# A change to a kernel

A Trainium2 kernel in raw Bass. Each change is traced through the code before it is run; then its result is given, and at the end why.

## The kernel

This version passes the check below. Parts that the changes do not touch are left out, as marked.

~~~python
from contextlib import ExitStack
import numpy as np
import concourse.bass as bass
from concourse import mybir
F32 = mybir.dt.float32
F32R = mybir.dt.float32r
BF16 = mybir.dt.bfloat16
I32 = mybir.dt.int32
ALU = mybir.AluOpType
ACT = mybir.ActivationFunctionType
AX = mybir.AxisListType
P = 128
BATCH, SEQ, H = 32, 64, 256
NH, HD = 16, 16
CC, CHD = 128, 8
INTER = 688
N_TOK = BATCH * SEQ
TILES = 2
GT = TILES * P
GROUPS = N_TOK // GT
HC = H // P
# ... lines 22 to 28 left out
N_TILES = N_TOK // P
N_SLOT = N_TILES + 1
N_BOTH = 4
RANK_EXPERT, RANK_END = 16, 25
N_SORT = N_TILES - N_BOTH
# ... lines 34 to 36 left out
NB = 8
N_IN = 4
NX = 3
NEG = -1.0e30
RG = 32
C_ID, C_H16, C_H8, C_CAUS, C_BLK, C_ROPE, C_IOTA, C_NEXT, C_UP, C_THR, C_END = np.cumsum(
    [0, P, 2, 4, SEQ, P, 2 * HD, 1, 1, P, N_SLOT]).tolist()
def shape_constants():
# ... lines 45 to 59 left out
    c[:, C_THR:C_THR + N_SLOT] = np.arange(N_SLOT) * P
    return c
def xattn_kernel(nc, d, out):
    ctx = ExitStack()
    with ctx:
# ... lines 65 to 74 left out
        for s in ("hi", "lo"):
            with nc.sbuf_tensor(f"over_gu_{s}", [P, N_TILES, H], F32) as rows:
                late_rows.append(rows)
            w_gu.append(sb(f"w_gu_{s}", [P, 2, HC, 2 * INTER], F32R))
        h3, out_rows = [[rows[:, i, :] for i in range(N_TILES)] for rows in late_rows]
# ... lines 80 to 82 left out
        h2_rows = nc.dram_tensor("h2_rows", (N_SLOT * P, H), F32, kind="Internal").ap()
        h3_rows = nc.dram_tensor("h3_rows", (N_SLOT * P, H), F32, kind="Internal").ap()
# ... lines 85 to 89 left out
        w_memT = sb("w_memT", [P, 2 * H])
        w_gate = sb("w_gate", [P, HC, H])
# ... lines 92 to 95 left out
        ident = cst[:, C_ID:C_ID + P]
# ... lines 97 to 106 left out
        slot_i = sb("slot_i", [P, N_TILES], I32)
        expert_i = sb("expert_i", [P, N_TILES], I32)
        slot_q = sb("slot_q", [P, N_TILES], I32)
        expert_q = sb("expert_q", [P, N_TILES], I32)
        tally = sb("tally", [P, 2, 2, N_TILES])
# ... lines 112 to 124 left out
        ss4 = sb("ss4", [P, NB])
        var4 = sb("var4", [P, NB])
        rstd4 = sb("rstd4", [P, NB])
# ... lines 128 to 132 left out
        E = [sb(f"E{t}", [P, NH * SEQ]) for t in range(TILES)]
# ... lines 134 to 143 left out
        mss = sb("mss", [P, 2])
        m_sqr = sb("m_sqr", [P, H])
        mvar = sb("mvar", [P, 2])
        mrh = sb("mrh", [P, 2])
        mrr = sb("mrr", [P, 2])
        th_all = sb("th", [P, 4 * P])
        th = [th_all[:, 2 * k * P:2 * (k + 1) * P] for k in range(2)]
        hid = sb("hid", [P, NJ * P])
        scr = [hid[:, 0:4 * P], th_all[:, :]]
        with nc.sbuf_tensor("raw", [P, 4, 3 * H], F32) as raw:
            pass
        hidT = [sb(f"hidT_{s}", [P, NJ, P], F32R) for s in ("hi", "lo")]
        xm = [sb(f"xm{k}", [P, H]) for k in range(NX)]
        ms = [[sb(f"ms{k}_{s}", [P, HC, P], F32R) for s in ("hi", "lo")] for k in range(2)]
        rk = [sb(f"rk{k}", [P, 2, N_TILES]) for k in range(5)]
        late = [sb(f"late{t}", [P, 6 * H]) for t in range(2)] + [over_qkv[:, k, :] for k in range(2)] + [over_att[:, k, :] for k in range(4)]
# ... lines 160 to 166 stand in the diff
        z = [late_piece(u, 4 * H, 5 * H) for u in range(NB)]
# ... lines 168 to 174 stand in the diff
        yz = [xyz[t][:, 1:3, :].rearrange("p b (a w) -> p (b a) w", w=P) for t in range(TILES)]
        X = [xy[t][:, 0, :] for t in range(TILES)]
        Y = [xy[t][:, 1, :] for t in range(TILES)]
        Z = [xyz[t][:, 2, :] for t in range(TILES)]
        B = [ctx.enter_context(nc.psum_tensor(f"b_ps{t}", [P, 512], F32)) for t in range(TILES)]
        L = [Z[0], Z[1], X[0], X[1], Y[0], Y[1], B[0][:, :], B[1][:, :]]
        def m_banks(m):
            if m in (N_SLOT - 3, N_SLOT - 2):
                return xy[m - (N_SLOT - 3)][:, 0, :], xy[m - (N_SLOT - 3)][:, 1, :]
            k = m if m < N_SLOT - 3 else N_SLOT - 3
            return B[k % 2][:, :], B[1 - k % 2][:, :]
        def m_before(m):
            return None if m in (0, N_SLOT - 3, N_SLOT - 2) else m - 1 if m < N_SLOT - 3 else N_SLOT - 4
        names = """ld_cst ld_pos ld_ln ld_wa ld_wb ld_x ld_xs sx ld_q0 ld_q1 ld_q2 st_q0 st_q1 ld_qkv0 ld_qkv1 ld_ca ld_cb ld_bias ld_norm
            wsplit_hi wsplit_lo  pos_step rope_ps rope_ready zeroed
            route_t_step route_t_ready small_ready cq_ready
            q_ss q_r qT_ps qx_hi qx_lo qk_ps qv_ps qa_out qb_out
            rope_a rope_b qr_ready kr_ready vb_ready q_ps k_ps qT_ready kTa_ready kT_ready sa_ps s_ps max_ready sub_ready exp_ready
            pT_psx pT_psy pT_readyx pT_ready pv_ps rec_ready att_ready attT_ps attT_hi attT_lo dense_ps h1a h1_ready ss1 r2
            h1T_ps h1T_ready cq_ps ckv_ps cvb_ready cqT_ready ckT_ready csa_ps cs_ps cmax csub cexp
# ... lines 195 to 201 stand in the diff
            return 2 * n + t + 1
        def add_turned(eng, t, part, done):
            cols = slice(part * H, (part + 1) * H)
            eng.tensor_tensor(qk[t][:, cols], E[t][:, cols], E[t][:, 2 * H + part * H:2 * H + (part + 1) * H], ALU.add).then_inc(done, 1)
        def expand(eng, t, kT_ps, heads, g0, g1, done):
            mask = cst[:, C_H16:C_H16 + 2] if heads == 2 else cst[:, C_H8:C_H8 + 4]
            shape = [P, g1 - g0, heads, SEQ]
            return eng.tensor_tensor(kT[t][:, g0 * heads * SEQ:g1 * heads * SEQ].rearrange("p (g h k) -> p g h k", g=g1 - g0, h=heads),
                                     kT_ps[:, g0 * SEQ:g1 * SEQ].rearrange("p (g k) -> p g k", g=g1 - g0).unsqueeze(2).to_broadcast(shape),
                                     mask.unsqueeze(1).unsqueeze(3).to_broadcast(shape), ALU.mult).then_inc(done, 1)
        def index(n, t):
            return TILES * n + t
        def late_set(n, t):
            return divmod(index(n, t), NB)[::-1]
        def q_first(s):
            return 2 * min(s, N_BOTH) + max(s - N_BOTH, 0)
# ... lines 218 to 258 left out
        for g, nm in enumerate(("gate", "up")):
# ... lines 260 to 263 left out
        N_GU = len(split)
# ... lines 265 to 279 left out
        ORDER = (
# ... lines 281 to 309 left out
            ("W1", dict(
# ... lines 311 to 314 left out
                act="""
# ... lines 316 to 319 left out
                    wsplit:15 q_out:20 cprobT:2 cscore:3 wsplit:16 wsplit:17 cprobT:3 cctxT:2 wsplit:18 rope:4 fold:0
# ... lines 321 to 330 left out
                pe="""
# ... lines 332 to 334 left out
                    q_v:19 q_qk:19 cscore_a:3 q_T:16 cscore:3 q_qk:20 q_v:20 cprobT:2 cpv:2 cprobT:3 cctxT:2 fold:0
                    cpv:3 cctxT:3 cdense:2 cdense:3""",
            )),
            ("W2", dict(
# ... lines 339 to 344 left out
                dve="""
                    qkT:4 qkT:5 score:4 miT:0 score:5 gu0:0 gu1:0 probT:4 probT:5 gu2:0 hT0:0 pv:4 pv:5 hT1:0 ctxT:4
                    dense:4 ctxT:5 miT:1 down:0 dense:5 gu0:1 cscore:4 gu1:1 cscore:5 gu2:1 cprobT:4 hT0:1 cprobT:5
                    hT1:1 cpv:4 rope:6 cpv:5 rope:7 cdense:4 down:1 cdense:5""",
                pool="""
                    m_sq:0 get:6 sort:2 sort:3 m_sq:1 get:7 dense:4 dense:5 rope:6 rope:7""",
                pe="""
                    qkT:4 qkT:5 score_a:4 score:4 score_a:5 miT:0 score:5 gu0:0 probT:4 gu1:0 probT:5 gu2:0 hT0:0 pv:4
                    pv:5 hT1:0 ctxT:4 ctxT:5 miT:1 dense:4 down:0 h1T:4 dense:5 cproj:4 gu0:1 cscore_a:4 h1T:5
                    cscore:4 cproj:5 gu1:1 cscore_a:5 cscore:5 gu2:1 cprobT:4 hT0:1 cprobT:5 hT1:1 cpv:4 cpv:5 cctxT:4
                    down:1 cctxT:5 cdense:4 cdense:5""",
            )),
            ("W3", dict(
# ... lines 358 to 363 left out
                dve="""
                    qkT:6 qkT:7 score:6 miT:2 score:7 gu0:2 gu1:2 probT:6 probT:7 gu2:2 hT0:2 pv:6 pv:7 hT1:2 ctxT:6
                    dense:6 ctxT:7 miT:3 down:2 dense:7 gu0:3 cscore:6 gu1:3 cscore:7 gu2:3 cprobT:6 hT0:3 cprobT:7
                    hT1:3 cpv:6 rope:8 cpv:7 rope:9 cdense:6 down:3 cdense:7""",
                pool="""
                    m_sq:2 get:8 sort:4 sort:5 m_sq:3 get:9 dense:6 dense:7 rope:8 rope:9""",
                pe="""
                    qkT:6 qkT:7 score_a:6 score:6 score_a:7 miT:2 score:7 gu0:2 probT:6 gu1:2 probT:7 gu2:2 hT0:2 pv:6
                    pv:7 hT1:2 ctxT:6 ctxT:7 miT:3 dense:6 down:2 h1T:6 dense:7 cproj:6 gu0:3 cscore_a:6 h1T:7
                    cscore:6 cproj:7 gu1:3 cscore_a:7 cscore:7 gu2:3 cprobT:6 hT0:3 cprobT:7 hT1:3 cpv:6 cpv:7 cctxT:6
                    down:3 cctxT:7 cdense:6 cdense:7""",
            )),
            ("W4", dict(
# ... lines 377 to 382 left out
                dve="""
                    qkT:8 qkT:9 score:8 miT:4 score:9 gu0:4 gu1:4 probT:8 probT:9 gu2:4 hT0:4 pv:8 pv:9 hT1:4 ctxT:8
                    dense:8 ctxT:9 miT:5 down:4 dense:9 gu0:5 cscore:8 gu1:5 cscore:9 gu2:5 cprobT:8 hT0:5 cprobT:9
                    hT1:5 cpv:8 rope:10 cpv:9 rope:11 cdense:8 down:5 cdense:9""",
                pool="""
                    m_sq:4 get:10 sort:6 sort:7 m_sq:5 get:11 dense:8 dense:9 rope:10 rope:11""",
                pe="""
                    qkT:8 qkT:9 score_a:8 score:8 score_a:9 miT:4 score:9 gu0:4 probT:8 gu1:4 probT:9 gu2:4 hT0:4 pv:8
                    pv:9 hT1:4 ctxT:8 ctxT:9 miT:5 dense:8 down:4 h1T:8 dense:9 cproj:8 gu0:5 cscore_a:8 h1T:9
                    cscore:8 cproj:9 gu1:5 cscore_a:9 cscore:9 gu2:5 cprobT:8 hT0:5 cprobT:9 hT1:5 cpv:8 cpv:9 cctxT:8
                    down:5 cctxT:9 cdense:8 cdense:9""",
            )),
            ("W5", dict(
# ... lines 396 to 401 left out
                dve="""
                    qkT:10 qkT:11 score:10 miT:6 score:11 gu0:6 gu1:6 probT:10 probT:11 gu2:6 hT0:6 pv:10 pv:11 hT1:6
                    ctxT:10 dense:10 ctxT:11 miT:7 down:6 dense:11 gu0:7 cscore:10 gu1:7 cscore:11 gu2:7 cprobT:10
                    hT0:7 cprobT:11 hT1:7 cpv:10 rope:12 cpv:11 rope:13 cdense:10 down:7 cdense:11""",
                pool="""
                    m_sq:6 get:12 sort:8 sort:9 m_sq:7 get:13 dense:10 dense:11 rope:12 rope:13""",
                pe="""
                    qkT:10 qkT:11 score_a:10 score:10 score_a:11 miT:6 score:11 gu0:6 probT:10 gu1:6 probT:11 gu2:6
                    hT0:6 pv:10 pv:11 hT1:6 ctxT:10 ctxT:11 miT:7 dense:10 down:6 h1T:10 dense:11 cproj:10 gu0:7
                    cscore_a:10 h1T:11 cscore:10 cproj:11 gu1:7 cscore_a:11 cscore:11 gu2:7 cprobT:10 hT0:7 cprobT:11
                    hT1:7 cpv:10 cpv:11 cctxT:10 down:7 cctxT:11 cdense:10 cdense:11""",
            )),
            ("W6", dict(
# ... lines 415 to 420 left out
                dve="""
                    qkT:12 qkT:13 score:12 miT:8 score:13 gu0:8 gu1:8 probT:12 probT:13 gu2:8 hT0:8 pv:12 pv:13 hT1:8
                    ctxT:12 dense:12 ctxT:13 miT:9 down:8 dense:13 gu0:9 cscore:12 gu1:9 cscore:13 gu2:9 cprobT:12
                    hT0:9 cprobT:13 hT1:9 cpv:12 rope:14 cpv:13 rope:15 cdense:12 down:9 cdense:13""",
                pool="""
                    m_sq:8 get:14 sort:10 sort:11 m_sq:9 get:15 dense:12 dense:13 rope:14 rope:15""",
                pe="""
                    qkT:12 qkT:13 score_a:12 score:12 score_a:13 miT:8 score:13 gu0:8 probT:12 gu1:8 probT:13 gu2:8
                    hT0:8 pv:12 pv:13 hT1:8 ctxT:12 ctxT:13 miT:9 dense:12 down:8 h1T:12 dense:13 cproj:12 gu0:9
                    cscore_a:12 h1T:13 cscore:12 cproj:13 gu1:9 cscore_a:13 cscore:13 gu2:9 cprobT:12 hT0:9 cprobT:13
                    hT1:9 cpv:12 cpv:13 cctxT:12 down:9 cctxT:13 cdense:12 cdense:13""",
            )),
            ("W7", dict(
# ... lines 434 to 439 left out
                dve="""
                    qkT:14 qkT:15 score:14 miT:10 score:15 probT:14 gu0:10 probT:15 gu1:10 pv:14 hT0:10 ctxT:14 gu2:10
                    pv:15 hT1:10 dense:14 ctxT:15 dense:15 down:10 miT:11 cscore:14 gu0:11 gu1:11 cprobT:14 cscore:15
                    gu2:11 hT0:11 cprobT:15 hT1:11 cpv:14 down:11 cpv:15 cdense:14 cdense:15""",
                pool="""
                    m_sq:10 sort:12 m_sq:11 dense:14 dense:15 sort:13""",
                pe="""
                    qkT:14 qkT:15 score_a:14 score:14 score_a:15 miT:10 score:15 gu0:10 probT:14 gu1:10 probT:15 pv:14
                    gu2:10 hT0:10 ctxT:14 pv:15 dense:14 hT1:10 down:10 h1T:14 ctxT:15 miT:11 cproj:14 dense:15
                    cscore_a:14 cscore:14 h1T:15 gu0:11 gu1:11 cproj:15 cprobT:14 cscore_a:15 cscore:15 gu2:11 hT0:11
                    cpv:14 cprobT:15 hT1:11 down:11 cctxT:14 cpv:15 cctxT:15 cdense:14 cdense:15""",
            )),
            ("MID", dict(
                sp="""
                    m_in:12 load_cb:0 m_in:14 m_in:13 m_out:12 m_in:15 m_out:13 m_in:16 m_out:14 m_out:15 m_out:16""",
                act="""
                    miT:12 m_sq:12 gu0:12 gu1:12 gu2:12 hT0:12 mem:0 mem:1 hT1:12 m_sq:13 miT:13 m_sq:14 gu0:13 gu1:13
                    miT:14 gu2:13 miT:15 hT0:13 hT1:13 gu0:14 gu1:14 hT0:14 m_sq:15 gu2:14 gu0:15 hT1:14 gu1:15
                    m_sq:16 miT:16 gu2:15 hT0:15 gu0:16 hT1:15 gu1:16 gu2:16 hT0:16 hT1:16 mem:2 mem:3 mem:4 mem:5
                    mem:6 mem:7""",
                dve="""
                    miT:12 gu0:12 gu1:12 gu2:12 hT0:12 hT1:12 down:12 miT:13 gu0:13 gu1:13 miT:14 gu2:13 miT:15 hT0:13
                    hT1:13 gu0:14 gu1:14 down:13 hT0:14 gu2:14 gu0:15 hT1:14 gu1:15 miT:16 gu2:15 hT0:15 down:14
                    gu0:16 gu1:16 hT1:15 gu2:16 hT0:16 down:15 hT1:16 down:16""",
                pool="""
                    sort:14 sort:15 m_sq:12 m_sq:13 m_sq:14 m_sq:15 m_sq:16""",
                pe="""
                    miT:12 gu0:12 gu1:12 gu2:12 hT0:12 mem:0 mem:1 hT1:12 down:12 miT:13 miT:14 gu0:13 gu1:13 gu2:13
                    gu0:14 miT:15 hT0:13 hT1:13 gu1:14 down:13 hT0:14 gu2:14 gu0:15 gu1:15 hT1:14 down:14 miT:16
                    gu2:15 hT0:15 gu0:16 hT1:15 gu1:16 gu2:16 down:15 hT0:16 hT1:16 mem:2 down:16 mem:3 mem:4 mem:5
                    mem:6 mem:7""",
            )),
            ("L1", dict(
                sp="""
# ... lines 474 to 487 stand in the diff
                    attnT:6 fuse:4 mscore:7 gate:5 mscore:8 fin:3 attnT:7 attnT:8 fin:4 fuse:5 mscore:9 mscore:10
                    attnT:9 attnT:10 fin:5 gate:6 fuse:6 gate:7 mscore:11 fin:6 fuse:7 attnT:11 gate:8 fin:7 mscore:12
                    fuse:8 attnT:12 gate:9 mscore:13 fuse:9 mscore:14 attnT:13 gate:10 attnT:14 fuse:10 fin:8 gate:11
                    mscore:15 fin:9 attnT:15 gate:12 fin:10 fuse:11 gate:13 fuse:12 fuse:13 gate:14 fin:11 fuse:14
                    gate:15 fin:12 fuse:15 fin:13 fin:14 fin:15""",
                pool="""
                    h3_in:0 h3_in:1 h3_in:2 h3_in:3 h3_in:4 h3_in:5 h3_in:6 h3_in:7 h3_in:8 fuse:0 h3_in:11 h3_in:12
# ... lines 495 to 507 stand in the diff
            for tag, order in ORDER:
                for name, i in [s.split(":") for s in (order if isinstance(order, str) else order.get(who, "")).split()]:
                    if name in steps:
                        steps[name](*divmod(int(i), TILES))
        block = ctx.enter_context(nc.Block())
        @block.sync
        def _(sp):
            def q_in(n, t):
                s = index(n, t)
                if s >= N_BOTH:
                    sp.wait_ge(S["sx"], 16 * N_SORT)
                if s >= len(xq):
                    sp.wait_ge(S["q_ss"], s + 1 - len(xq))
                    sp.wait_ge(S["qT_ps"], s + 1 - len(xq))
                sp.dma_start(xq[s % 3][:, :], sorted_rows(d["x"], s) if s < N_BOTH else sorted_rows(x_rows, s - N_BOTH)).then_inc(S[f"ld_q{s % 3}"], 16)
            def q_st(n, t):
# ... lines 524 to 540 left out
            def m_in(n, t):
                m = index(n, t)
                last = min(m + 1, N_TILES - 1)
                sp.wait_ge(S["sorted0"], 16 * (last // 2 + 1))
                sp.wait_ge(S["sorted1"], 16 * ((last + 1) // 2))
# ... lines 546 to 550 left out
            def m_out(n, t):
                m = index(n, t)
                sp.wait_ge(S["y_ready"], m + 1)
# ... lines 554 to 570 left out
            def load_wb(n, t):
                sp.dma_start(w_mem[:, :, :], d["W_mem"].rearrange("(c p) n -> p c n", p=P)).then_inc(S["ld_wb"], 16)
                sp.dma_start(w_gate2, d["W_gateT"][H:2 * H, :].rearrange("(c p) n -> p c n", p=P)).then_inc(S["ld_wb"], 16)
                sp.dma_start(w_memT[:, 0:H], d["W_memT"]).then_inc(S["ld_wb"], 16)
                sp.dma_start(w_gate[:, :, :], d["W_gateT"][0:H, :].rearrange("(c p) n -> p c n", p=P)).then_inc(S["ld_wb"], 16)
# ... lines 576 to 600 left out
            sp.wait_ge(stored, 16 * N_TILES)
        @block.scalar
        def _(act):
            def wsplit(n, t):
# ... lines 605 to 613 left out
                scale = ln[:, norm[0], norm[1]:norm[1] + 1] if norm else 2.0 if k >= N_GU else 1.0
                act.activation(hi, staged(k), ACT.Copy, scale=scale).then_inc(S["wsplit_hi"], 1)
            def square_sum(src, scratch, k, t, done):
                act.activation(scratch, src, ACT.Square, scale=((CHD if k == 1 else 1) / H) ** 0.5, accum_out=ss[:, k, t:t + 1]).then_inc(done, 1)
            def q_sq(n, t):
# ... lines 619 to 622 left out
                act.activation(q_sqr, xq[s % 3][:, :], ACT.Square, scale=H ** -0.5, accum_out=q_ss[:, s:s + 1]).then_inc(S["q_ss"], 1)
            def q_T(n, t):
# ... lines 625 to 629 left out
                act.activation(xs[s % 2][0][:, :, :], turn_bank(s).rearrange("p (c q) -> p c q", c=HC), ACT.Copy).then_inc(S["qx_hi"], 1)
            def q_out(n, t):
# ... lines 632 to 639 left out
                if s < N_BOTH:
                    qkv_free(act, s, False)
                    act.activation(qkv_t[s % 2][:, 0:2 * H], q_banks(r)[0], ACT.Copy, scale=q_part[:, 0, s:s + 1]).then_inc(S["qa_out"], 1)
                else:
                    if s >= N_BOTH + 2:
                        act.wait_ge(S[f"st_q{r % 2}"], 16 * ((s - N_BOTH) // 2))
                    act.activation(qrow[r % 2][:, 0:2 * H], q_banks(r)[0], ACT.Copy, scale=q_rstd[:, s:s + 1]).then_inc(S["qa_out"], 1)
            def rope_v(n, t):
# ... lines 648 to 653 left out
                for b in range(2):
                    rows = slice(b * SEQ, (b + 1) * SEQ)
                    for e in range(2):
                        act.activation(vb[t][e * SEQ:(e + 1) * SEQ, b, :, e, 0:HD], v[rows, :, e, :], ACT.Copy).then_inc(S["vb_ready"], 1)
            def qkT(n, t):
                act.wait_ge(S["q_ps"], tl(n, t))
                act.activation(qT[t][:, 0:2, :], Y[t][:, 0:H].rearrange("p (c q) -> p c q", c=HC), ACT.Copy).then_inc(S["qT_ready"], 1)
            def score(n, t):
                for b in range(2):
                    act.wait_ge(S["sub_ready"], half(n, t, b))
                    act.activation(E[t][:, b * 512:(b + 1) * 512], E[t][:, b * 512:(b + 1) * 512], ACT.Exp,
                                   scale=HD ** -0.5).then_inc(S["exp_ready"], 1)
            def probT(n, t):
                act.wait_ge(S["pT_psx"], tl(n, t))
                act.activation(pT[t][:, 0:4, :], X[t].rearrange("p (a q) -> p a q", a=4), ACT.Copy).then_inc(S["pT_readyx"], 1)
            def ctxT(n, t):
                act.wait_ge(S["attT_ps"], tl(n, t))
                act.activation(attT[t][0][:, :, :], Y[t][:, 0:H].rearrange("p (c q) -> p c q", c=HC), ACT.Copy).then_inc(S["attT_hi"], 1)
                act.wait_ge(S["ckT_ready"], tl(n, t))
                v = Z[t][:, P:P + CC].rearrange("p (a e k) -> p a e k", e=2, k=CHD)
                for b in range(2):
                    rows = slice(b * SEQ, (b + 1) * SEQ)
                    for e in range(2):
                        act.activation(vb[t][e * SEQ:(e + 1) * SEQ, b, :, e, HD - CHD:HD], v[rows, :, e, :], ACT.Copy).then_inc(S["cvb_ready"], 1)
# ... lines 678 to 680 left out
            def h1T_(n, t):
                act.wait_ge(S["h1T_ps"], tl(n, t))
                act.activation(h1T[t][:, :, :], Z[t][:, 0:H].rearrange("p (c q) -> p c q", c=HC), ACT.Copy).then_inc(S["h1T_ready"], 1)
            def cproj(n, t):
                act.wait_ge(S["cq_ps"], tl(n, t))
                act.activation(qT[t][:, 0, :], Y[t][:, 0:CC], ACT.Copy).then_inc(S["cqT_ready"], 1)
            def cscore(n, t):
                act.wait_ge(S["r2"], 2 * tl(n, t))
                for b in range(2):
                    act.wait_ge(S["csub"], half(n, t, b))
                    act.activation(E[t][:, b * 512:(b + 1) * 512], E[t][:, b * 512:(b + 1) * 512], ACT.Exp,
                                   scale=rstd[:, 1, t:t + 1]).then_inc(S["cexp"], 1)
            def cprobT(n, t):
                act.wait_ge(S["cpT_psx"], tl(n, t))
                act.activation(pT[t][:, 0:4, :], X[t].rearrange("p (a q) -> p a q", a=4), ACT.Copy).then_inc(S["cpT_readyx"], 1)
            def cctxT(n, t):
                act.wait_ge(S["cattT_ps"], tl(n, t))
                act.activation(cattT[t], Y[t][:, 0:CC], ACT.Copy).then_inc(S["cattT_ready"], 1)
            def m_sq(n, t):
# ... lines 700 to 703 left out
                act.activation(m_sqr[:, :], xm[m % NX][:, :], ACT.Square, scale=2.0 * H ** -0.5,
                               accum_out=mss[:, m % 2:m % 2 + 1]).then_inc(S["mss_ready"], 1)
            def miT(n, t):
# ... lines 707 to 710 left out
                act.activation(ms[m % 2][0][:, :, :], m_banks(m)[1][:, 0:H].rearrange("p (c q) -> p c q", c=HC), ACT.Copy).then_inc(S["m_hi"], 1)
            def gu(j):
                w = CHUNKS[j][1] - CHUNKS[j][0]
                def step(n, t):
                    m = index(n, t)
                    i = NC * m + j
                    act.wait_ge(S["gu_ps"], i + 1)
                    act.wait_ge(S["mr_step"], 3 * m + 3)
                    if i >= 2:
                        act.wait_ge(S["hid_ready"], i - 1)
                    act.activation(th[i % 2][:, 0:w], m_banks(m)[j % 2][:, 0:w], ACT.Tanh, scale=mrh[:, m % 2:m % 2 + 1]).then_inc(S["th_ready"], 1)
                return step
            def hT(part):
                j0, j1 = ((0, 4), (4, NJ))[part]
                def step(n, t):
                    m = index(n, t)
                    act.wait_ge(S["hT_ps"], 2 * m + part + 1)
                    if m:
                        act.wait_ge(S["down_ps"], m)
                    act.activation(hidT[0][:, j0:j1, :], m_banks(m)[1 - part][:, 0:(j1 - j0) * P].rearrange("p (j q) -> p j q", q=P),
                                   ACT.Copy).then_inc(S["hT_hi"], 1)
                return step
            def fold(n, t):
# ... lines 734 to 742 stand in the diff
                act.activation(h3T[u], L[u][:, 0:H].rearrange("p (c q) -> p c q", c=HC), ACT.Copy).then_inc(S["h3T_ready"], 1)
            def hw(n, t):
                u, turn = late_set(n, t)
                act.wait_ge(S["hw_ps"], tl(n, t))
                act.activation(hwT[u], L[u][:, 0:P], ACT.Copy, scale=H ** -0.5).then_inc(S["hw_ready"], 1)
            def mscore(n, t):
                u, turn = late_set(n, t)
                act.wait_ge(S["mmax"], tl(n, t))
                act.activation(mw[u], L[u][:, 0:P], ACT.Exp, bias=mm[:, u, 0:1], accum_out=mm[:, u, 1:2]).then_inc(S["mexp"], 1)
            def attnT(n, t):
# ... lines 753 to 758 stand in the diff
                act.activation(z[u], z[u], ACT.Tanh, scale=0.5).then_inc(S["tz_ready"], 1)
            def fuse(n, t):
                u, turn = late_set(n, t)
                act.wait_ge(S["fused_ready"], tl(n, t))
# ... lines 763 to 769 stand in the diff
                dve.wait_ge(S["ld_cst"], 32)
                dve.tensor_copy(ident_h[:, :], ident)
                dve.tensor_tensor(ident_q[:, :, :], ident[:, 0:SEQ].unsqueeze(1).to_broadcast([P, 2, SEQ]),
                                  ident[:, SEQ:P].unsqueeze(1).to_broadcast([P, 2, SEQ]), ALU.add)
                dve.tensor_copy(causal_h[:, :, :], cst[:, C_CAUS:C_CAUS + SEQ].unsqueeze(1).to_broadcast([P, 8, SEQ]))
                dve.tensor_copy(block_h[:, :], cst[:, C_BLK:C_BLK + P])
                dve.wait_ge(S["ld_pos"], 32)
                dve.tensor_copy(pos_f[0], pos_i).then_inc(S["pos_step"], 1)
                dve.wait_ge(S["pos_step"], 1)
                dve.tensor_scalar(pos_f[1], pos_f[0], 0.0, float(SEQ), ALU.is_lt, ALU.mult).then_inc(S["pos_step"], 1)
                dve.wait_ge(S["pos_step"], 2)
                dve.tensor_tensor(pos_f[2], pos_f[0], pos_f[1], ALU.add).then_inc(S["pos_step"], 1)
                dve.wait_ge(S["pos_step"], 3)
                dve.tensor_scalar(pos_f[0], pos_f[2], 0.0, float(SEQ - 1), ALU.max, ALU.min).then_inc(S["pos_step"], 1)
                dve.wait_ge(S["pos_step"], 4)
                dve.tensor_scalar(pos_f[1], pos_f[0], cst[0:SEQ, C_IOTA:C_IOTA + 1], None, ALU.is_equal).then_inc(S["pos_step"], 1)
            def table(n, t):
# ... lines 787 to 799 left out
            thr = cst[:, C_THR:C_THR + N_TILES]
# ... lines 801 to 868 left out
            def rank(n, t):
                dve.wait_ge(S["rank_ps"], 1)
                dve.tensor_copy(tally[:, :, :, :].rearrange("p s a i -> p (s a i)"), B[1][:, 0:4 * N_TILES]).then_inc(S["tally_ready"], 1)
# ... lines 872 to 877 left out
            def rank4(n, t):
                dve.wait_ge(S["rank_step"], RANK_END)
                place_in_expert(0, N_TILES, RANK_END)
            def rank5(n, t):
                slot_experts(0, N_TILES, RANK_END, expert_i)
            def rank6(n, t):
                token_slots(0, N_TILES, RANK_END, slot_i)
            def wsplit(n, t):
# ... lines 886 to 891 left out
                elif k >= N_GU:
# ... lines 893 to 1029 left out
            def hT(part):
                j0, j1 = ((0, 4), (4, NJ))[part]
                def step(n, t):
                    m = index(n, t)
                    dve.wait_ge(S["hT_hi"], 2 * m + part + 1)
                    dve.tensor_tensor(hidT[1][:, j0:j1, :], m_banks(m)[1 - part][:, 0:(j1 - j0) * P].rearrange("p (j q) -> p j q", q=P),
                                      hidT[0][:, j0:j1, :].bitcast(F32), ALU.subtract).then_inc(S["hT_lo"], 1)
                return step
            def down(n, t):
                m = index(n, t)
                dve.wait_ge(S["down_ps"], m + 1)
                dve.tensor_tensor(xm[m % NX][:, :], m_banks(m)[1][:, 0:H], xm[m % NX][:, :], ALU.add).then_inc(S["y_ready"], 1)
            def mscore(n, t):
                u, turn = late_set(n, t)
                dve.wait_ge(S["ms_ps"], tl(n, t))
                dve.tensor_reduce(mm[:, u, 0:1], L[u][:, 0:P], AX.X, ALU.max, negate=True).then_inc(S["mmax"], 1)
            def attnT(n, t):
                u, turn = late_set(n, t)
                dve.wait_ge(S["mexp"], tl(n, t))
                dve.reciprocal(mm[:, u, 2:3], mm[:, u, 1:2]).then_inc(S["mrec"], 1)
                dve.wait_ge(S["mrec"], 2 * tl(n, t) - 1)
                dve.tensor_scalar(mw[u], mw[u], mm[:, u, 2:3], None, ALU.mult).then_inc(S["mrec"], 1)
            def gate(n, t):
                u, turn = late_set(n, t)
                dve.wait_ge(S["gate_ps"], tl(n, t))
# ... lines 1055 to 1057 left out
                if turn:
                    dve.wait_ge(S["ss4"], tl(n, t) - NB)
                dve.tensor_tensor(z[u], L[u][:, H:2 * H], b_gate[:, :], ALU.add).then_inc(S["zb_ready"], 1)
            def fuse(n, t):
                i, (u, turn) = index(n, t), late_set(n, t)
                dve.wait_ge(S["tz_ready"], tl(n, t))
                dve.scalar_tensor_tensor(out=z[u], in0=z[u], scalar=1.0, in1=L[u][:, 0:H],
                                         op0=ALU.add, op1=ALU.mult).then_inc(S["gm_ready"], 1)
                dve.wait_ge(S["gm_ready"], tl(n, t))
                dve.tensor_tensor(h3[i], z[u], h3[i], ALU.add).then_inc(S["fused_ready"], 1)
            def fin(n, t):
                i, (u, turn) = index(n, t), late_set(n, t)
# ... lines 1070 to 1072 left out
            run("dve", dve, dict(pos=pos_step, table=table, route_t=route_t_step, wsplit=wsplit, q_T=q_T, q_out=q_out, rope=rope_q, qkT=qkT, score=score, probT=probT, pv=pv, ctxT=ctxT, dense=dense,
                          cscore=cscore, cprobT=cprobT, cpv=cpv, cdense=cdense, rank=rank, rank2=rank2, rank3=rank3, rank4=rank4, rank5=rank5, rank6=rank6, miT=miT, gu0=gu(0), gu1=gu(1), gu2=gu(2),
                          hT0=hT(0), hT1=hT(1), down=down,
                          mscore=mscore, attnT=attnT, gate=gate, fuse=fuse, fin=fin))
        @block.gpsimd
        def _(pool):
# ... lines 1079 to 1159 left out
            def h3_in(n, t):
                i = index(n, t)
                if i == 0:
                    for k in range(NX):
                        pool.wait_ge(S[f"st_m{k}"], 16 * ((N_SLOT + NX - 1 - k) // NX))
# ... lines 1165 to 1168 left out
            def fuse(n, t):
                u, turn = late_set(n, t)
# ... lines 1171 to 1174 left out
            run("pool", pool, dict(x_sort=x_sort, q_sq=q_sq, get=get, rope=rope_add, dense=dense, sort=sort, m_sq=m_sq, h3_in=h3_in, fuse=fuse))
        @block.tensor
        def _(pe):
# ... lines 1178 to 1188 left out
            def chosen(w, m):
                return w[:, bass.ds(expert[m], 1)] if m < N_TILES else w[:, 1:2]
# ... lines 1191 to 1194 left out
            def q_T(n, t):
# ... lines 1196 to 1209 left out
                for c in range(HC):
                    last = pe.transpose(turn_bank(s)[:, c * P:(c + 1) * P], xq[s % 3][:, c * P:(c + 1) * P], ident)
                last.then_inc(S["qT_ps"], 1)
            def x_product(r, o, a, b):
# ... lines 1214 to 1217 left out
                for c in range(HC):
                    last = split_product(o, [xs[s % 2][u][:, c, :] for u in range(2)],
                                         [q_chosen(w_qkv[u][:, :, c, a:b], r).rearrange("p a n -> p (a n)") for u in range(2)],
                                         start=(c == 0), stop=(c == HC - 1))
                return last
# ... lines 1223 to 1234 left out
            def qkT(n, t):
# ... lines 1236 to 1241 left out
                for c in range(HC):
                    last = pe.transpose(Z[t][:, c * P:(c + 1) * P], qk[t][:, H + c * P:H + (c + 1) * P], ident)
                last.then_inc(S["k_ps"], 1)
# ... lines 1245 to 1247 left out
                for c in range(HC):
                    last = pe.transpose(Y[t][:, c * P:(c + 1) * P], qk[t][:, c * P:(c + 1) * P], ident)
                last.then_inc(S["q_ps"], 1)
            def strip_scores(t, turn, c, chunks, masked, done):
                w = 2 * SEQ * 2 // chunks
                for strip in range(4):
                    b, hp = (strip + turn) % 2, strip // 2
# ... lines 1255 to 1257 left out
                    last = pe.matmul(xy[t][q, hp, o:o + w], qT[t][rows, c, q], kT[t][rows, (2 * c + b) * w:(2 * c + b + 1) * w],
                                     start=not masked, stop=True, skip_group_check=True)
                    if c == chunks - 1 and (strip == 3 or strip == 1 and turn == 1):
                        last.then_inc(done, 1)
            def score_a(n, t):
# ... lines 1263 to 1265 left out
                for hp in range(2):
                    rows = slice(hp * SEQ, (hp + 1) * SEQ)
                    pe.matmul(xy[t][:, hp, :], ident_q[rows, :, :].rearrange("p a q -> p (a q)"),
                              causal_h[rows, :, :].rearrange("p h k -> p (h k)"), start=True, stop=True, skip_group_check=True)
# ... lines 1270 to 1276 left out
            def turn_probs(n, t, exp_ready, psx, psy):
                for a in range(PAIRS):
                    if a % 4 == 0:
                        pe.wait_ge(exp_ready, half(n, t, a // 4))
                    last = pe.transpose(xy[t][:, a // 4, (a % 4) * P:(a % 4 + 1) * P], E[t][:, a * P:(a + 1) * P], ident)
                    if a == 3:
                        last.then_inc(psx, 1)
                last.then_inc(psy, 1)
            def probT(n, t):
                turn_probs(n, t, S["exp_ready"], S["pT_psx"], S["pT_psy"])
            def apply(t, hd, done):
                for k in range(PAIRS):
                    a = 4 * (k % 4 // 2) + 2 * (k // 4) + k % 2 if hd == HD else k
                    for b in range(2):
                        q = slice(b * SEQ, (b + 1) * SEQ)
                        last = pe.matmul(yz[t][q, a, 0:2 * (hd + 1)], pT[t][:, k, q], vb[t][:, b, a, :, HD - hd:HD + 1], start=True, stop=True)
                last.then_inc(done, 1)
# ... lines 1294 to 1298 left out
            def ctxT(n, t):
                pe.wait_ge(S["att_ready"], tl(n, t))
                for c in range(HC):
                    last = pe.transpose(Y[t][:, c * P:(c + 1) * P], att[t][:, c * P:(c + 1) * P], ident)
                last.then_inc(S["attT_ps"], 1)
# ... lines 1304 to 1309 left out
            def dense(n, t):
# ... lines 1311 to 1313 left out
                for c in range(HC):
                    last = split_product(X[t], [attT[t][s][:, c, :] for s in range(2)],
                                         [w_dense[s][:, c, :, :].rearrange("p e n -> p (e n)") for s in range(2)],
                                         start=(c == 0), stop=(c == HC - 1))
                last.then_inc(S["dense_ps"], 1)
            def h1T_(n, t):
                pe.wait_ge(S["h1_ready"], tl(n, t))
                pe.wait_ge(S["cvb_ready"], 4 * tl(n, t))
                for c in range(HC):
                    last = pe.transpose(Z[t][:, c * P:(c + 1) * P], h1[t][:, c * P:(c + 1) * P], ident)
                last.then_inc(S["h1T_ps"], 1)
            def cproj(n, t):
# ... lines 1326 to 1328 left out
                for c in range(HC):
                    last = pe.matmul(Y[t][:, 0:P], w_cq[:, c, :], h1T[t][:, c, :], start=(c == 0), stop=(c == HC - 1))
                last.then_inc(S["cq_ps"], 1)
# ... lines 1332 to 1343 left out
            def cctxT(n, t):
                pe.wait_ge(S["catt_ready"], tl(n, t))
                pe.transpose(Y[t][:, 0:CC], att[t][:, 0:CC], ident).then_inc(S["cattT_ps"], 1)
# ... lines 1347 to 1349 left out
            def rank(n, t):
# ... lines 1351 to 1353 left out
                pe.matmul(B[1][:, 0:2 * N_TILES], cst[:, C_UP:C_UP + P], hot, start=True, stop=True)
                pe.matmul(B[1][:, 2 * N_TILES:4 * N_TILES], ones[:, :], hot, start=True, stop=True).then_inc(S["rank_ps"], 1)
            def miT(n, t):
# ... lines 1357 to 1361 left out
                expert[m] = pe.value_load(expert_i[0:1, m:m + 1], min_val=0, max_val=1) if m < N_TILES else 1
# ... lines 1363 to 1365 left out
                for c in range(HC):
                    last = pe.transpose(m_banks(m)[1][:, c * P:(c + 1) * P], xm[m % NX][:, c * P:(c + 1) * P], ident)
                last.then_inc(S["miT_ps"], 1)
            def gu(j):
                c0, c1 = CHUNKS[j]
                def step(n, t):
# ... lines 1372 to 1374 left out
                    if m == 0 and j == 0:
                        pe.wait_ge(S["wsplit_lo"], N_GU)
                        pe.wait_ge(S["fold_ready"], 1)
                    if j == 0 and m_before(m) is not None:
                        pe.wait_ge(S["y_ready"], m_before(m) + 1)
# ... lines 1380 to 1389 left out
                    for c in range(HC):
                        last = pe.matmul(o, ms[m % 2][1][:, c, :], weights(0, c), start=False, stop=(c == HC - 1))
                    last.then_inc(S["gu_ps"], 1)
                return step
            def hT(part):
                j0, j1 = ((0, 4), (4, NJ))[part]
                def step(n, t):
                    m = index(n, t)
                    pe.wait_ge(S["hid_ready"], NC * m + 2 + part)
                    for j in range(j0, j1):
                        last = pe.transpose(m_banks(m)[1 - part][:, (j - j0) * P:(j - j0 + 1) * P], hid[:, j * P:(j + 1) * P], ident)
                    last.then_inc(S["hT_ps"], 1)
                return step
            def down(n, t):
                m = index(n, t)
                if m == 0:
                    pe.wait_ge(S["wsplit_lo"], len(split))
                for j in range(NJ):
                    if j in (0, 4):
                        pe.wait_ge(S["hT_lo"], 2 * m + 1 + j // 4)
                    last = split_product(m_banks(m)[1][:, 0:H], [hidT[s][:, j, :] for s in range(2)],
                                         [chosen(w_down[s][:, j, :, :], m).rearrange("p a n -> p (a n)") for s in range(2)],
                                         start=(j == 0), stop=(j == NJ - 1))
                last.then_inc(S["down_ps"], 1)
            def memory(n, t):
# ... lines 1415 to 1433 stand in the diff
            def hw(n, t):
                u, turn = late_set(n, t)
                pe.wait_ge(S["h3T_ready"], tl(n, t))
                for c in range(HC):
                    last = pe.matmul(L[u][:, 0:P], w_mem[:, c, :], h3T[u][:, c, :], start=(c == 0), stop=(c == HC - 1))
                last.then_inc(S["hw_ps"], 1)
            def fold(n, t):
                pe.wait_ge(S["ld_wb"], 16 * 4)
                pe.wait_ge(S["qa_out"], N_QP)
                for c in range(HC):
                    last = pe.matmul(B[0][:, 0:H], w_mem[:, c, :], w_gate2[:, c, :], start=(c == 0), stop=(c == HC - 1))
                last.then_inc(S["fold_ps"], 1)
            def mscore(n, t):
                u, turn = late_set(n, t)
                pe.wait_ge(S["hw_ready"], tl(n, t))
                pe.matmul(L[u][:, 0:P], ident_h[:, :], block_h[:, :], start=True, stop=False)
                pe.matmul(L[u][:, 0:P], hwT[u], memory(n, t), start=False, stop=True).then_inc(S["ms_ps"], 1)
            def attnT(n, t):
# ... lines 1452 to 1467 stand in the diff
    a = {k: np.asarray(v) for k, v in inputs.items()}
    feeds = {k: a[k] for k in a if k.startswith("L0_xattn_") and not k.startswith("L0_xattn_ln_")}
    for k in "vl":
        w = a[f"L0_xattn_{k}_up"]
        feeds[f"L0_xattn_{k}_up"] = np.concatenate([w[:, INTER - REST:], w[:, :INTER - REST]], 1)
    norms = [a["L0_xattn_" + k] for k in ("ln_in_w", "ln_post_cross_w", "ln_post_attn_w")]
    feeds.update(
        x=a["x"].reshape(N_TOK, H), xT=a["x"].reshape(N_TOK, H).T, ctxT=a["ctx_1024"].reshape(N_TOK, CC).T,
        types=a["mask_BxS_ik0"].reshape(1, N_TOK), pos=a["pos_1xS"],
        W_mem=a["L1_xattn_W_mem"], W_memT=a["L1_xattn_W_mem"].T, W_gateT=a["L1_xattn_W_gate"].T, b_gate=a["L1_xattn_b_gate"], w_norm=a["L1_xattn_norm_w"],
        ln=np.stack(norms).reshape(3 * HC, P).T, consts=shape_constants(),
    )
    types = a["mask_BxS_ik0"].reshape(N_TOK)
    feeds["types_t"] = np.concatenate([types.reshape(-1, P).T, np.append(types[1:], types[:1]).reshape(-1, P).T], 1)
    nc = bacc.Bacc("TRN2", target_bir_lowering=False, num_devices=1)
    arrays, d = {}, {}
# ... lines 1484 to 1491 left out
~~~

## The check

Each version is built for the chip and then run in the instruction-level simulator with its race detector on. The run must end, and the outputs must be finite and agree with the reference within bounds. A version can fail by a data race, a semaphore race, a deadlock, NaN or inf, wrong values, a read of memory that it has not written, or a refusal by the build. The simulator fills memory that was never written with NaN and refuses most reads of bytes that still belong to an earlier tile.

## Change 1, to the kernel above

~~~diff
--- before.py
+++ after.py
@@ -160,7 +160,8 @@
         def late_piece(u, a, b):
             return late[u][:, a:b]
         h3T = [late_piece(u, 0, H).rearrange("p (c q) -> p c q", c=HC) for u in range(NB)]
-        mpg = [late_piece(u, H, 3 * H) for u in range(NB)]
+        mcT = [late_piece(u, H, H + P) for u in range(NB)]
+        mem_rows = [late_piece(i // 2, 5 * H + i % 2 * P, 5 * H + (i % 2 + 1) * P) for i in range(N_TILES)]
         mw = [late_piece(u, 3 * H, 3 * H + P) for u in range(NB)]
         hwT = mw
         mwT = [late_piece(u, 3 * H + P, 4 * H) for u in range(NB)]
@@ -168,7 +169,7 @@
         q_sqr = late_piece(1, 0, H)
         mm = sb("mm", [P, NB, 4])
         pos_i = late[0][0:SEQ, 0:P].bitcast(I32)
-        w_gate2 = mpg[1].rearrange("p (c n) -> p c n", c=HC)
+        w_gate2 = late_piece(1, H, 3 * H).rearrange("p (c n) -> p c n", c=HC)
         pos_f = [late[0][0:SEQ, P:2 * P], mwT[0][0:SEQ, :], mwT[1][0:SEQ, :]]
         xyz = [ctx.enter_context(nc.psum_tensor(f"xyz{t}", [P, 3, 512], F32)) for t in range(TILES)]
         xy = [xyz[t][:, 0:2, :] for t in range(TILES)]
@@ -195,7 +196,7 @@
             cpT_psx cpT_psy cpT_readyx cpT_ready cpv_ps crec catt_ready cattT_ps cattT_ready cdense_ps h2_ready
             rank_ps rank_step tally_ready blank dram_zero dram_zero1 sorted0 sorted1 ld_m0 ld_m1 ld_m2 mss_ready mr_step
             miT_ps m_hi m_lo gu_ps th_ready gt_ready hid_ready hT_ps hT_hi hT_lo down_ps y_ready st_m0 st_m1 st_m2 ld_h30 ld_h31 ld_h32 ld_h33 h3T_ps h3T_ready
-            hw_ps hw_ready mem_ps mem_ready fold_ps fold_ready ms_ps mmax mexp mrec mwT_ps mwT_ready gate_ps
+            hw_ps hw_ready mem_ps mem_ready mc_ps mc_ready fold_ps fold_ready ms_ps mmax mexp mrec mwT_ps mwT_ready gate_ps
             zb_ready tz_ready gm_ready fused_ready ss4 r4 out_ready""".split()
         S = {n: sem(n) for n in names}
         def tl(n, t):
@@ -474,14 +475,7 @@
                     store:0 store:1 store:2 store:3 store:4 store:5 store:6 store:7 store:8 store:9 store:10 store:11
                     store:12 store:13 store:14 store:15""",
                 act="""
-                    h3T:0 hw:0 h3T:1 hw:1 h3T:2 h3T:3 mscore:0 hw:2 mscore:1 hw:3 attnT:0 h3T:4 mscore:2 mscore:3 hw:4
-                    attnT:1 gate:0 attnT:2 mscore:4 gate:1 h3T:5 h3T:6 h3T:7 mem:8 fuse:0 fuse:1 hw:5 gate:2 h3T:8
-                    hw:6 mscore:5 attnT:3 attnT:4 fuse:2 mem:9 mscore:6 hw:7 gate:3 attnT:5 fuse:3 h3T:9 hw:8 mem:10
-                    gate:4 attnT:6 h3T:10 fuse:4 mscore:7 hw:9 mscore:8 mem:11 hw:10 gate:5 mem:12 h3T:11 attnT:7
-                    fuse:5 mscore:9 mscore:10 attnT:8 hw:11 attnT:9 gate:6 mem:13 gate:7 fuse:6 mscore:11 h3T:12
-                    mem:14 h3T:13 fuse:7 attnT:10 h3T:14 mem:15 hw:12 h3T:15 attnT:11 gate:8 mscore:12 hw:13 hw:14
-                    gate:9 hw:15 mscore:13 mscore:14 fuse:8 attnT:12 gate:10 fuse:9 attnT:13 attnT:14 fuse:10 gate:11
-                    mscore:15 gate:12 fuse:11 gate:13 attnT:15 fuse:12 gate:14 fuse:13 gate:15 fuse:14 fuse:15""",
+                    h3T:0 hw:0 h3T:1 hw:1 h3T:2 h3T:3 mscore:0 hw:2 mscore:1 hw:3 attnT:0 mctx:0 h3T:4 mscore:2 mscore:3 hw:4 attnT:1 mctx:1 gate:0 attnT:2 mctx:2 mscore:4 gate:1 h3T:5 h3T:6 h3T:7 fuse:0 fuse:1 hw:5 gate:2 h3T:8 hw:6 mscore:5 attnT:3 mctx:3 attnT:4 mctx:4 fuse:2 mscore:6 hw:7 gate:3 attnT:5 mctx:5 fuse:3 h3T:9 hw:8 gate:4 attnT:6 mctx:6 h3T:10 fuse:4 mscore:7 hw:9 mscore:8 hw:10 gate:5 h3T:11 attnT:7 mctx:7 fuse:5 mscore:9 mscore:10 attnT:8 mctx:8 hw:11 attnT:9 mctx:9 gate:6 gate:7 fuse:6 mscore:11 h3T:12 h3T:13 fuse:7 attnT:10 mctx:10 h3T:14 hw:12 h3T:15 attnT:11 mctx:11 gate:8 mscore:12 hw:13 hw:14 gate:9 hw:15 mscore:13 mscore:14 fuse:8 attnT:12 mctx:12 gate:10 fuse:9 attnT:13 mctx:13 attnT:14 mctx:14 fuse:10 gate:11 mscore:15 gate:12 fuse:11 gate:13 attnT:15 mctx:15 fuse:12 gate:14 fuse:13 gate:15 fuse:14 fuse:15""",
                 dve="""
                     mscore:0 mscore:1 attnT:0 mscore:2 mscore:3 attnT:1 attnT:2 gate:0 fuse:0 attnT:3 mscore:4 gate:1
                     attnT:4 fuse:1 gate:2 mscore:5 fuse:2 fin:0 mscore:6 fin:1 gate:3 attnT:5 fuse:3 fin:2 gate:4
@@ -495,13 +489,7 @@
                     h3_in:9 fuse:1 h3_in:10 fuse:2 fuse:3 h3_in:13 fuse:4 h3_in:14 h3_in:15 fuse:5 fuse:6 fuse:7
                     fuse:8 fuse:9 fuse:10 fuse:11 fuse:12 fuse:13 fuse:14 fuse:15""",
                 pe="""
-                    h3T:0 hw:0 h3T:1 hw:1 h3T:2 mscore:0 h3T:3 mscore:1 hw:2 hw:3 h3T:4 attnT:0 mscore:2 mscore:3
-                    gate:0 attnT:1 hw:4 h3T:5 h3T:6 h3T:7 mscore:4 attnT:2 gate:1 mem:8 gate:2 attnT:3 hw:5 hw:6
-                    attnT:4 mscore:5 h3T:8 mem:9 mscore:6 hw:7 gate:3 gate:4 hw:8 attnT:5 h3T:9 mem:10 gate:5 h3T:10
-                    mscore:7 attnT:6 mscore:8 hw:9 mem:11 mem:12 hw:10 h3T:11 attnT:7 attnT:8 mscore:9 mscore:10
-                    gate:6 hw:11 attnT:9 mem:13 gate:7 mscore:11 h3T:12 mem:14 h3T:13 gate:8 attnT:10 h3T:14 mem:15
-                    hw:12 hw:13 h3T:15 attnT:11 mscore:12 hw:14 gate:9 mscore:13 mscore:14 hw:15 attnT:12 gate:10
-                    attnT:13 gate:11 attnT:14 mscore:15 gate:12 gate:13 attnT:15 gate:14 gate:15""",
+                    h3T:0 hw:0 h3T:1 hw:1 h3T:2 mscore:0 h3T:3 mscore:1 hw:2 hw:3 h3T:4 attnT:0 mctx:0 mscore:2 mscore:3 gate:0 attnT:1 hw:4 mctx:1 h3T:5 h3T:6 h3T:7 mscore:4 attnT:2 mctx:2 gate:1 gate:2 attnT:3 hw:5 hw:6 attnT:4 mscore:5 h3T:8 mctx:3 mctx:4 mscore:6 hw:7 gate:3 gate:4 hw:8 attnT:5 mctx:5 h3T:9 gate:5 h3T:10 mscore:7 attnT:6 mctx:6 mscore:8 hw:9 hw:10 h3T:11 attnT:7 mctx:7 attnT:8 mscore:9 mscore:10 mctx:8 gate:6 hw:11 attnT:9 mctx:9 gate:7 mscore:11 h3T:12 h3T:13 gate:8 attnT:10 mctx:10 h3T:14 hw:12 hw:13 h3T:15 attnT:11 mctx:11 mscore:12 hw:14 gate:9 mscore:13 mscore:14 hw:15 attnT:12 mctx:12 gate:10 attnT:13 mctx:13 gate:11 attnT:14 mctx:14 mscore:15 gate:12 gate:13 attnT:15 mctx:15 gate:14 gate:15""",
             )),
         )
         def run(who, eng, steps):
@@ -734,9 +722,9 @@
                 act.wait_ge(S["fold_ps"], 1)
                 act.activation(w_memT[:, H:2 * H], B[0][:, 0:H], ACT.Copy, scale=2.0).then_inc(S["fold_ready"], 1)
             def mem(n, t):
-                u, turn = late_set(n, t)
-                act.wait_ge(S["mem_ps"], tl(n, t))
-                act.activation(mpg[u], L[u], ACT.Copy, scale=0.5).then_inc(S["mem_ready"], 1)
+                k = index(n, t)
+                act.wait_ge(S["mem_ps"], k + 1)
+                act.activation(late_piece(k, 5 * H, 6 * H), L[k][:, 0:H], ACT.Copy).then_inc(S["mem_ready"], 1)
             def h3T_(n, t):
                 u, turn = late_set(n, t)
                 act.wait_ge(S["h3T_ps"], tl(n, t))
@@ -753,6 +741,10 @@
                 u, turn = late_set(n, t)
                 act.wait_ge(S["mwT_ps"], tl(n, t))
                 act.activation(mwT[u], L[u][:, P:2 * P], ACT.Copy).then_inc(S["mwT_ready"], 1)
+            def mctx(n, t):
+                u, turn = late_set(n, t)
+                act.wait_ge(S["mc_ps"], tl(n, t))
+                act.activation(mcT[u], L[u][:, 0:P], ACT.Copy, scale=0.5).then_inc(S["mc_ready"], 1)
             def gate(n, t):
                 u, turn = late_set(n, t)
                 act.wait_ge(S["zb_ready"], tl(n, t))
@@ -763,7 +755,7 @@
                 act.activation(z[u], h3[index(n, t)], ACT.Square, scale=H ** -0.5, accum_out=ss4[:, u:u + 1]).then_inc(S["ss4"], 1)
             run("act", act, dict(wsplit=wsplit, q_sq=q_sq, q_T=q_T, q_out=q_out, rope=rope_v, qkT=qkT, score=score, probT=probT, ctxT=ctxT, dense=dense, h1T=h1T_,
                           cproj=cproj, cscore=cscore, cprobT=cprobT, cctxT=cctxT, m_sq=m_sq, miT=miT, gu0=gu(0), gu1=gu(1), gu2=gu(2),
-                          hT0=hT(0), hT1=hT(1), mem=mem, h3T=h3T_, hw=hw, fold=fold, mscore=mscore, attnT=attnT, gate=gate, fuse=fuse))
+                          hT0=hT(0), hT1=hT(1), mem=mem, h3T=h3T_, hw=hw, fold=fold, mscore=mscore, attnT=attnT, mctx=mctx, gate=gate, fuse=fuse))
         @block.vector
         def _(dve):
             def pos_step(n, t):
@@ -1415,19 +1407,22 @@
                 i = index(n, t)
                 return ctx_all[i // 4][:, i % 4 * P:(i % 4 + 1) * P]
             def mem(n, t):
-                i, (u, turn) = index(n, t), late_set(n, t)
-                if i == 0:
+                k = index(n, t)
+                if k == 0:
                     pe.wait_ge(S["ld_cb"], 16 * 4)
                     pe.wait_ge(S["catt_ready"], N_TILES)
-                if turn:
-                    pe.wait_ge(S["gm_ready"], i + 1 - NB)
-                elif u >= 2:
-                    pe.wait_ge(S["y_ready"], N_SLOT - 2 + u % 2 if u < 6 else N_SLOT)
-                pe.matmul(L[u], memory(n, t), w_memT[:, :], start=True, stop=True).then_inc(S["mem_ps"], 1)
+                if k >= 2:
+                    pe.wait_ge(S["y_ready"], N_SLOT - 2 + k % 2 if k < 6 else N_SLOT)
+                for t in range(TILES):
+                    last = pe.transpose(L[k][:, t * P:(t + 1) * P], memory(k, t), ident)
+                last.then_inc(S["mem_ps"], 1)
             def h3T_(n, t):
                 i, (u, turn) = index(n, t), late_set(n, t)
                 pe.wait_ge(S[f"ld_h3{i % N_IN}"], 16 * (i // N_IN) + 16)
-                pe.wait_ge(S["mem_ready"], tl(n, t))
+                if turn:
+                    pe.wait_ge(S["gm_ready"], i + 1 - NB)
+                else:
+                    pe.wait_ge(S["mem_ready"], i + 1)
                 for c in range(HC):
                     last = pe.transpose(L[u][:, c * P:(c + 1) * P], h3[i][:, c * P:(c + 1) * P], ident)
                 last.then_inc(S["h3T_ps"], 1)
@@ -1452,16 +1447,21 @@
                 u, turn = late_set(n, t)
                 pe.wait_ge(S["mrec"], 2 * tl(n, t))
                 pe.transpose(L[u][:, P:2 * P], mw[u], ident).then_inc(S["mwT_ps"], 1)
+            def mctx(n, t):
+                i, (u, turn) = index(n, t), late_set(n, t)
+                pe.wait_ge(S["mwT_ready"], tl(n, t))
+                pe.wait_ge(S["mem_ready"], i // 2 + 1)
+                pe.matmul(L[u][:, 0:P], mem_rows[i], mwT[u], start=True, stop=True).then_inc(S["mc_ps"], 1)
             def gate(n, t):
                 u, turn = late_set(n, t)
-                pe.wait_ge(S["mwT_ready"], tl(n, t))
-                pe.matmul(L[u][:, 0:H], mwT[u], mpg[u][:, 0:H], start=True, stop=True)
-                for c in range(HC):
-                    pe.matmul(L[u][:, H:2 * H], h3T[u][:, c, :], w_gate[:, c, :], start=(c == 0), stop=False)
-                pe.matmul(L[u][:, H:2 * H], mwT[u], mpg[u][:, H:2 * H], start=False, stop=True).then_inc(S["gate_ps"], 1)
+                pe.wait_ge(S["mc_ready"], tl(n, t))
+                pe.matmul(L[u], mcT[u], w_memT[:, :], start=True, stop=False, skip_group_check=True)
+                for c in range(HC):
+                    last = pe.matmul(L[u][:, H:2 * H], h3T[u][:, c, :], w_gate[:, c, :], start=False, stop=(c == HC - 1), skip_group_check=True)
+                last.then_inc(S["gate_ps"], 1)
             run("pe", pe, dict(table=table, q_T=q_T, q_qk=q_qk, q_v=q_v, qkT=qkT, score_a=score_a, score=score, probT=probT, pv=pv, ctxT=ctxT, dense=dense, h1T=h1T_, cproj=cproj,
                          cscore_a=cscore_a, cscore=cscore, cprobT=cprobT, cpv=cpv, cctxT=cctxT, cdense=cdense, rank=rank, miT=miT, gu0=gu(0), gu1=gu(1), gu2=gu(2),
-                         hT0=hT(0), hT1=hT(1), down=down, mem=mem, h3T=h3T_, hw=hw, fold=fold, mscore=mscore, attnT=attnT, gate=gate))
+                         hT0=hT(0), hT1=hT(1), down=down, mem=mem, h3T=h3T_, hw=hw, fold=fold, mscore=mscore, attnT=attnT, mctx=mctx, gate=gate))
 def kernel(**inputs):
     import concourse.bacc as bacc
     from concourse.bass_utils import run_bass_kernel_spmd
~~~

### Trace

1. The diff, hunk by hunk.
- Names: `mpg` (late H:3H) goes. `mcT[u]` = late H:H+P and `mem_rows[i]` = 128 columns inside late[i//2] 5H:6H come in.
- `w_gate2` keeps late[1] H:3H under a direct name.
- Semaphores `mc_ps` and `mc_ready` are added.
- L1 lists for act and pe: `mem:8`..`mem:15` go, `mctx:0`..`mctx:15` are added. The MID lists keep `mem:0`..`mem:7`.
- act `mem` copies L[k][:, 0:H] to late[k] 5H:6H; act `mctx` copies L[u][:, 0:P] times 0.5 to mcT.
- pe `mem` makes two transposes; pe `h3T_` has new waits; pe `mctx` is new; pe `gate` is rewritten.

2. Algebra and shapes. `memory` is [CC, 128 tokens], since `mscore` uses it as moving operand against hwT. Its transpose is [tokens, CC]. `pe.matmul(L[u][:, 0:P], mem_rows[i], mwT[u])` contracts over memory tokens and gives [CC, queries]. That, times 0.5, is stationary against w_memT [CC, 2H] and gives [queries, 2H]. The old form was mwT.T @ (0.5 * memory.T @ w_memT), the same product regrouped. The factor 2.0 of `fold` in the second half still meets one factor 0.5.

3. Indices of `mem`. For k=0 the loop takes memory(0,0) and memory(0,1), tiles 0 and 1; for k=3 tiles 6 and 7; for k=7 tiles 14 and 15. The loop variable shadows t only after `k = index(n, t)`. Columns 0:128 and 128:256 land in late[k] 5H:5H+P and 5H+P:6H, which are mem_rows[2k] and mem_rows[2k+1]. The act copy shape is [P,256] on both sides.

4. Is mem_rows written before it is read? `pe.wait_ge(S["mem_ready"], i // 2 + 1)`: i=0 needs 1, i=9 needs 5, i=15 needs 8. act increments once for each of eight copies. The count reaches exactly 8.

5. Do other bytes share late 5H:6H? The pieces are h3T 0:H, mcT H:H+P, mw and mwT 3H:4H, z 4H:5H. `w_gate2` ends at 3H, `q_sqr` at H, the pos pieces in late[0] at 4H. Nothing printed touches 5H:6H. For u>=2 these columns overlay `over_qkv` and `over_att`, whose underlying buffers lie in omitted lines. mem:2 comes after `hT1:16` on act, and pe waited for y_ready 15. Slot 14's load follows all the sorts (`last` = 15 gives sorted0 128 and sorted1 128), so the attention stage has ended. The exact tenants of those last 1 KiB pieces are not shown.

6. PSUM for `mem`. k=0 and 1 use Z after catt_ready 16. k=2 uses X[0], held by slot 14, and waits for 15; k=3 uses X[1], slot 15, and waits for 16; k=4 waits for 15, k=5 for 16. k=6 and 7 use B, last held by slot 16, and wait for 17. On pe, `mem:2` precedes `down:16` but needs only down:14; `mem:6` follows down:16. No wait on itself arises.

7. Removed waits. Old mem:8.. waited for gm_ready i-7 before writing L[u]. Now `h3T_` is first to write L[u] on the second turn and has `pe.wait_ge(S["gm_ready"], i + 1 - NB)`: i=8 needs 1, i=15 needs 8. That increment sits on the DVE read of L[u][:, 0:H]; the read of H:2H came earlier through zb_ready and tz_ready. On the first turn mem_ready i+1 covers act's read of the same bank. Is h3T[u] free for act to rewrite? gate(i-8) completed before gm_ready, so yes.

8. Bank use inside one tile. Exp reads L[u] 0:P, then mexp, mrec, transpose into P:2P, act copy, mwT_ready i+1. `mctx` waits for just that, so no engine reads the bank when it writes 0:P. act `mctx` waits for mc_ps i+1; `gate` waits for mc_ready i+1. Both lists carry mctx in order 0 to 15, so counts match. Since act `attnT` precedes act `mctx`, the dropped mwT_ready wait of `gate` is implied.

9. Does the accumulation in `gate` hold? The first matmul writes all 512 columns with start=True, clearing and then setting every bit of the bank. The two w_gate matmuls with start=False add onto H:2H. The Trainium skill's PSUM page says a write without `first_mm` adds where the bit is set, which is what is wanted. Columns 0:H get no stop, but the same page says `last_mm` has no observable effect, and both calls set `skip_group_check=True`, as masked scores do. gate_ps is on the last matmul, and the skill's tensor engine page states that matmuls complete in program order, so the first product is finished too.

10. Operands. Output is 2 KiB, one bank; stationary is [128,128] fp32 from `sb` tensors. `ident` serves fp32 transposes elsewhere; memory's dtype declaration is left out, but it already multiplied w_memT. w_memT is complete, since pe waited for ld_wb 64 in `fold` and fold_ready 1 in gu0:0.

11. Reuse of mcT and mwT on the second turn. act mctx:8 writes mcT[0] after mc_ps 9. pe mctx:8 follows h3T:8, which waited for gm_ready 1, hence after gate:0 read mcT[0]. act attnT:8 writes mwT[0] after mwT_ps 9, later on pe than mctx:0. Both orders hold.

12. Can the new lists deadlock? Start: pe attnT:0, act attnT:0, pe mctx:0, act mctx:0, then act h3T:4, whose pe part is already issued; pe goes on to mscore:2, mscore:3, gate:0. Next, act hw:4 and attnT:1 meet pe attnT:1 and hw:4; pe mctx:1 follows; act mctx:1 and gate:0 proceed.
Middle: pe runs attnT:3 hw:5 hw:6 attnT:4 mscore:5 h3T:8 before mctx:3. mscore:5 needs act hw:5, h3T:8 needs fuse:0, both before act attnT:3. Act then takes attnT:3, mctx:3, attnT:4, mctx:4 against pe mctx:3, mctx:4.
Later: pe has attnT:8 mscore:9 mscore:10 mctx:8; act has mscore:9 mscore:10 attnT:8 mctx:8; DVE has mscore:9 mscore:10 before attnT:9. DVE attnT:10 precedes gate:6 and needs only act mscore:10.
pe gate:8 before attnT:10 needs mc_ready 9, given earlier. pe hw:15 before attnT:12 needs act h3T:15, given.
End: pe gate:12 gate:13 attnT:15 mctx:15 gate:14; act gate:12 fuse:11 gate:13 attnT:15 mctx:15; DVE attnT:15 gate:12 fin:10 fuse:11 gate:13. All advance.

13. Two more semaphores bring the printed list to about 150. Late buffers did not grow.

14. Weighing. No fault follows from the printed lines. The riskiest new access is the write and long life of mem_rows in the overlaid 5H:6H columns; the y_ready waits in `mem` close it in time, while its tenants remain unseen. The second risk is the open group in `gate`, covered by the full-bank start and `skip_group_check`. The forecast is that the version passes.

Verdict before the run: it passes the check (chance of passing: 87 in 100).

### Result

The version passed the check.

## Why change 1 passed

A near version deadlocked:

~~~text
DeadlockException: Deadlock detected!
simulate(): machine quiescent with 32 timeline(s) still parked — deadlock:
  core 0 I-1643: parked on SemWait { wait: SyncWait { sync_type: semaphore, id: 225, ant_name: Some("hw_ps"), wait_mode: sem_ge_imm, wait_value: Some(5), wait_reg: None }, receive_overhead_ns: 8 }
  core 0 I-3349: parked on SemWait { wait: SyncWait { sync_type: semaphore, id: 241, ant_name: Some("tz_ready"), wait_mode: sem_ge_imm, wait_value: Some(1), wait_reg: None }, receive_overhead_ns: 7 }
[cut]
~~~

From that version to this one (the hunks that bear on the fault; one other is left out):

~~~diff
--- before.py
+++ after.py
@@ -497,11 +490,5 @@
                     fuse:8 fuse:9 fuse:10 fuse:11 fuse:12 fuse:13 fuse:14 fuse:15""",
                 pe="""
-                    h3T:0 hw:0 h3T:1 hw:1 h3T:2 mscore:0 h3T:3 mscore:1 hw:2 hw:3 h3T:4 attnT:0 mctx:0 mscore:2 mscore:3
-                    gate:0 attnT:1 mctx:1 hw:4 h3T:5 h3T:6 h3T:7 mscore:4 attnT:2 mctx:2 gate:1 gate:2 attnT:3 mctx:3 hw:5 hw:6
-                    attnT:4 mctx:4 mscore:5 h3T:8 mscore:6 hw:7 gate:3 gate:4 hw:8 attnT:5 mctx:5 h3T:9 gate:5 h3T:10
-                    mscore:7 attnT:6 mctx:6 mscore:8 hw:9 hw:10 h3T:11 attnT:7 mctx:7 attnT:8 mctx:8 mscore:9 mscore:10
-                    gate:6 hw:11 attnT:9 mctx:9 gate:7 mscore:11 h3T:12 h3T:13 gate:8 attnT:10 mctx:10 h3T:14
-                    hw:12 hw:13 h3T:15 attnT:11 mctx:11 mscore:12 hw:14 gate:9 mscore:13 mscore:14 hw:15 attnT:12 mctx:12 gate:10
-                    attnT:13 mctx:13 gate:11 attnT:14 mctx:14 mscore:15 gate:12 gate:13 attnT:15 mctx:15 gate:14 gate:15""",
+                    h3T:0 hw:0 h3T:1 hw:1 h3T:2 mscore:0 h3T:3 mscore:1 hw:2 hw:3 h3T:4 attnT:0 mctx:0 mscore:2 mscore:3 gate:0 attnT:1 hw:4 mctx:1 h3T:5 h3T:6 h3T:7 mscore:4 attnT:2 mctx:2 gate:1 gate:2 attnT:3 hw:5 hw:6 attnT:4 mscore:5 h3T:8 mctx:3 mctx:4 mscore:6 hw:7 gate:3 gate:4 hw:8 attnT:5 mctx:5 h3T:9 gate:5 h3T:10 mscore:7 attnT:6 mctx:6 mscore:8 hw:9 hw:10 h3T:11 attnT:7 mctx:7 attnT:8 mscore:9 mscore:10 mctx:8 gate:6 hw:11 attnT:9 mctx:9 gate:7 mscore:11 h3T:12 h3T:13 gate:8 attnT:10 mctx:10 h3T:14 hw:12 hw:13 h3T:15 attnT:11 mctx:11 mscore:12 hw:14 gate:9 mscore:13 mscore:14 hw:15 attnT:12 mctx:12 gate:10 attnT:13 mctx:13 gate:11 attnT:14 mctx:14 mscore:15 gate:12 gate:13 attnT:15 mctx:15 gate:14 gate:15""",
             )),
         )
~~~

The easiest place to break was the slot of each `mctx` in the `pe` list. Its matmul waits for `mwT_ready`, which only act's `attnT` raises, and each engine runs its list in order. So everything act must finish before `attnT:i` has to be issued on pe ahead of `mctx:i`. That rule comes from the code.

The near version had pe `attnT:1 mctx:1 hw:4` against act `hw:4 attnT:1 mctx:1`. Act's `hw:4` waits for `hw_ps` 5. Pe would give that only after `mctx:1`, which waits for `mwT_ready` 2, and act gives that after `hw:4`. The message prints the `hw_ps` wait of 5. The parked `tz_ready` 1 is likely DVE's `fuse:0`, since act's `gate:0` stands behind `hw:4`. The pe side of the cycle is in the cut part.

This version has pe `attnT:1 hw:4 mctx:1`. It also places `mctx:3` behind `hw:5`, `mctx:4` behind `mscore:5`, and `mctx:8` behind `mscore:9 mscore:10`. By the lists each of those was a further cycle; no run shows them. The near version's act list stands in the hunk left out above; the act order quoted here is the one printed for this version.

On data, second-turn `h3T_` took over `S["gm_ready"], i + 1 - NB`, and `gate` opens the whole bank with `start=True`; by the PSUM page's rule the later `start=False` matmuls then add.

The trace in hindsight. The forecast was right. Step 12 decided it: it pairs act `hw:4`, `attnT:1` with pe `attnT:1`, `hw:4` and then `mctx:1`, and it checks the places of `mctx:3`, `mctx:4` and `mctx:8`, where the near version's lists also close cycles. Step 5 is incomplete in "the pos pieces in late[0] at 4H": it leaves out `pos_f[2]`, which is `mwT[1][0:SEQ, :]`, in late[1]. It still ends at 4H, so 5H:6H stays clear. Step 5 rested on left-out lines for the tenants of `over_qkv` and `over_att`, step 10 for the dtype of `memory`. Step 10 also says that the stationary operands come from `sb` tensors; for u>=2 `mcT` and `mem_rows` lie in `over_qkv` and `over_att`, whose declarations are left out. The pass settles these doubts for the simulator, along with the mixed-width accumulation in step 9; a chip run is not run.

To carry over. When a step is added to hand-ordered per-engine lists, take the semaphore it waits for, find the step that raises it, and check that everything ahead of that step on its own engine can finish without anything placed behind the new step.
